# Softmax row shift in the attention phase: one Vector pass with an accumulator on negated scores instead of a maximum reduction and a separate add

A Trainium2 kernel in raw Bass, reviewed for correctness before it was run.

## The reference

~~~python
import numpy as np
import jax
import jax.numpy as jnp
def _softmax(x, axis=-1):
    return jax.nn.softmax(x, axis=axis)
def _gelu(x):
    return jax.nn.gelu(x, approximate=True)
def _silu(x):
    return jax.nn.silu(x)
def _sigmoid(x):
    return jax.nn.sigmoid(x)
def _layernorm(x, axis=-1, eps=1e-05):
    m = jnp.mean(x, axis=axis, keepdims=True)
    v = jnp.var(x, axis=axis, keepdims=True)
    return (x - m) / jnp.sqrt(v + eps)
def _scatter_add(tgt, idx, src, axis=0):
    return tgt.at[idx].add(src)
def _segment_sum(src, seg, n):
    return jax.ops.segment_sum(src, seg, n)
kernel_name = 'mk_flamingo_gated_d1_seqx_r4_1268f4'
def setup_inputs(seed: int=0):
    np.random.seed(seed)
    _w = jnp.asarray
    def _rec_inputs():
        import jax
        import jax.numpy as jnp
        _rk = jax.random.key(seed)
        x = 0.002226 + 0.9996 * jax.random.normal(jax.random.fold_in(_rk, 1), (32, 112, 256), jnp.float32)
        _lenS = 112 - jax.random.randint(jax.random.fold_in(_rk, 7), (32,), 0, max(1, 112 // 4) + 1, jnp.int32)
        _lenS2 = 375 - jax.random.randint(jax.random.fold_in(_rk, 8), (32,), 0, max(1, 375 // 4) + 1, jnp.int32)
        _ctx_1024P = jax.random.normal(jax.random.fold_in(_rk, 11), (32, 16, 256), jnp.float32)
        _ctx_1024c = jax.random.dirichlet(jax.random.fold_in(_rk, 511), 0.3 * jnp.ones((16,), jnp.float32), (32, 375))
        _ctx_1024t = jnp.einsum('bsk,bkd->bsd', _ctx_1024c, _ctx_1024P)
        _ctx_1024t = _ctx_1024t * jax.lax.rsqrt(jnp.mean(jnp.square(_ctx_1024t)) + 1e-12) * 0.953939
        ctx_1024 = -0.000125008 + 0.999885 * (_ctx_1024t + 0.3 * jax.random.normal(jax.random.fold_in(_rk, 611), (32, 375, 256), jnp.float32))
        _g = jax.random.normal(jax.random.fold_in(_rk, 9001), (2, 1), jnp.float32)
        _g = jnp.sign(_g) * jnp.maximum(jnp.abs(_g), 1.0) + (_g == 0) * 1.0
        g_xattn = _g[0]
        g_ffn = _g[1]
        return (x, ctx_1024, g_xattn, g_ffn)
    x, ctx_1024, g_xattn, g_ffn = _rec_inputs()
    def _L0_xattn_setup():
        import jax, jax.numpy as jnp
        import numpy as np
        EPS = 1e-05
        def layer_norm(x, g, b):
            mu = jnp.mean(x, axis=-1, keepdims=True)
            var = jnp.var(x, axis=-1, keepdims=True)
            return (x - mu) * jax.lax.rsqrt(var + EPS) * g + b
        key = jax.random.key(seed)
        ks = jax.random.split(key, 8)
        dim, heads, dim_head = (256, 16, 64)
        inner = heads * dim_head
        b, n, m = (8, 1024, 64)
        s = dim ** (-0.5)
        return {'x': jax.random.normal(ks[0], (b, n, dim), jnp.float32), 'latents': jax.random.normal(ks[1], (b, m, dim), jnp.float32), 'ln_m_g': jnp.ones((dim,), jnp.float32), 'ln_m_b': jnp.zeros((dim,), jnp.float32), 'ln_l_g': jnp.ones((dim,), jnp.float32), 'ln_l_b': jnp.zeros((dim,), jnp.float32), 'Wq': jax.random.normal(ks[2], (dim, inner), jnp.float32) * s, 'Wkv': jax.random.normal(ks[3], (dim, 2 * inner), jnp.float32) * s, 'Wout': jax.random.normal(ks[4], (inner, dim), jnp.float32) * s}
    _L0_xattn_all = _L0_xattn_setup()
    _L0_xattn_in = {k: v for k, v in _L0_xattn_all.items() if k in ('ln_m_g', 'ln_m_b', 'ln_l_g', 'ln_l_b', 'Wq', 'Wkv', 'Wout')}
    del _L0_xattn_all
    def _L0_ffn_setup():
        import jax, jax.numpy as jnp
        import numpy as np
        TOP_K = 2
        key = jax.random.key(seed)
        ks = jax.random.split(key, 6)
        B, S, D, F, E = (2, 512, 256, 1024, 8)
        sd = 1.0 / np.sqrt(D)
        sf = 1.0 / np.sqrt(F)
        return {'x': jax.random.normal(ks[0], (B, S, D), jnp.float32), 'gate_w': jax.random.normal(ks[1], (D, E), jnp.float32) * sd, 'w1': jax.random.normal(ks[2], (E, D, F), jnp.float32) * sd, 'b1': jax.random.normal(ks[3], (E, F), jnp.float32) * 0.01, 'w2': jax.random.normal(ks[4], (E, F, D), jnp.float32) * sf, 'b2': jax.random.normal(ks[5], (E, D), jnp.float32) * 0.01}
    _L0_ffn_all = _L0_ffn_setup()
    _L0_ffn_in = {k: v for k, v in _L0_ffn_all.items() if k in ('gate_w', 'w1', 'b1', 'w2', 'b2')}
    del _L0_ffn_all
    return {'x': x, 'ctx_1024': ctx_1024, 'g_xattn': g_xattn, 'g_ffn': g_ffn, 'L0_xattn_ln_m_g': _L0_xattn_in['ln_m_g'], 'L0_xattn_ln_m_b': _L0_xattn_in['ln_m_b'], 'L0_xattn_ln_l_g': _L0_xattn_in['ln_l_g'], 'L0_xattn_ln_l_b': _L0_xattn_in['ln_l_b'], 'L0_xattn_Wq': _L0_xattn_in['Wq'], 'L0_xattn_Wkv': _L0_xattn_in['Wkv'], 'L0_xattn_Wout': _L0_xattn_in['Wout'], 'L0_ffn_gate_w': _L0_ffn_in['gate_w'], 'L0_ffn_w1': _L0_ffn_in['w1'], 'L0_ffn_b1': _L0_ffn_in['b1'], 'L0_ffn_w2': _L0_ffn_in['w2'], 'L0_ffn_b2': _L0_ffn_in['b2']}
def reference(x, ctx_1024, g_xattn, g_ffn, L0_xattn_ln_m_g, L0_xattn_ln_m_b, L0_xattn_ln_l_g, L0_xattn_ln_l_b, L0_xattn_Wq, L0_xattn_Wkv, L0_xattn_Wout, L0_ffn_gate_w, L0_ffn_w1, L0_ffn_b1, L0_ffn_w2, L0_ffn_b2):
    import jax
    import jax.numpy as jnp
    def _L0_xattn_ref(x, latents, ln_m_g, ln_m_b, ln_l_g, ln_l_b, Wq, Wkv, Wout):
        import jax, jax.numpy as jnp
        import numpy as np
        EPS = 1e-05
        def layer_norm(x, g, b):
            mu = jnp.mean(x, axis=-1, keepdims=True)
            var = jnp.var(x, axis=-1, keepdims=True)
            return (x - mu) * jax.lax.rsqrt(var + EPS) * g + b
        heads, dim_head = (16, 64)
        scale = dim_head ** (-0.5)
        x = layer_norm(x, ln_m_g, ln_m_b)
        lat = layer_norm(latents, ln_l_g, ln_l_b)
        b, m, _ = lat.shape
        q = lat @ Wq
        kv_input = jnp.concatenate([x, lat], axis=1)
        kv = kv_input @ Wkv
        k, v = jnp.split(kv, 2, axis=-1)
        def split_heads(t):
            return t.reshape(t.shape[0], t.shape[1], heads, dim_head).transpose(0, 2, 1, 3)
        q, k, v = (split_heads(q), split_heads(k), split_heads(v))
        dots = jnp.einsum('bhid,bhjd->bhij', q, k) * scale
        attn = jax.nn.softmax(dots, axis=-1)
        out = jnp.einsum('bhij,bhjd->bhid', attn, v)
        out = out.transpose(0, 2, 1, 3).reshape(b, m, heads * dim_head)
        return out @ Wout
    def _L0_ffn_ref(x, gate_w, w1, b1, w2, b2):
        import jax, jax.numpy as jnp
        import numpy as np
        TOP_K = 2
        B, S, D = x.shape
        T = B * S
        xf = x.reshape(T, D)
        gate_scores = jax.nn.softmax(xf @ gate_w, axis=-1)
        topk_scores, topk_idx = jax.lax.top_k(gate_scores, TOP_K)
        topk_scores = topk_scores / jnp.sum(topk_scores, axis=-1, keepdims=True)
        h = jax.nn.gelu(jnp.einsum('td,edf->etf', xf, w1) + b1[:, None, :], approximate=False)
        y = jnp.einsum('etf,efd->etd', h, w2) + b2[:, None, :]
        tok = jnp.arange(T)
        y_sel = y[topk_idx.T, tok[None, :]]
        out = jnp.einsum('kt,ktd->td', topk_scores.T, y_sel)
        return out.reshape(B, S, D)
    x = x + jnp.tanh(g_xattn[0]) * _L0_xattn_ref(ctx_1024, _layernorm(x, axis=-1), L0_xattn_ln_m_g, L0_xattn_ln_m_b, L0_xattn_ln_l_g, L0_xattn_ln_l_b, L0_xattn_Wq, L0_xattn_Wkv, L0_xattn_Wout)
    x = x + jnp.tanh(g_ffn[0]) * _L0_ffn_ref(_layernorm(x, axis=-1), L0_ffn_gate_w, L0_ffn_w1, L0_ffn_b1, L0_ffn_w2, L0_ffn_b2)
    return x
_drawn_inputs = setup_inputs
def setup_inputs(seed=0):
    import zlib
    import numpy as np
    out = dict(_drawn_inputs(seed))
    spreads = {'L0_xattn_ln_m_g': (1.0, 0.2),
     'L0_xattn_ln_m_b': (0.0, 0.1),
     'L0_xattn_ln_l_g': (1.0, 0.2),
     'L0_xattn_ln_l_b': (0.0, 0.1)}
    factors = {'L0_ffn_b1': 8.0, 'L0_ffn_b2': 8.0}
    for name, (base, spread) in spreads.items():
        noise = np.random.default_rng([zlib.crc32(name.encode()), seed]).standard_normal(out[name].shape)
        drawn = base * np.exp(spread * noise) if base else spread * noise
        out[name] = jnp.asarray(drawn.astype(out[name].dtype))
    for name, factor in factors.items():
        out[name] = (out[name] * factor).astype(out[name].dtype)
    return out
~~~

## The kernel before

This version passed the check below.

Parts that the change does not touch are left out, as marked.

~~~python
import concourse.bass as bass
from concourse import mybir
from contextlib import ExitStack
F32 = mybir.dt.float32
F32R = mybir.dt.float32r
F16 = mybir.dt.float16
I32 = mybir.dt.int32
U32 = mybir.dt.uint32
ALU = mybir.AluOpType
ACT = mybir.ActivationFunctionType
AX = mybir.AxisListType
NB, LQ, LC, D = 32, 112, 375, 256
H, DH = 16, 64
LK = LC + LQ
LKP = LK + LK % 2
KD = D // 128
CT, CP = 3, LC // 3
NP = H // 2
KT = 4
INNER = H * DH
E, TOPK, F = 8, 2, 1024
EPS = 1e-5
ROWS = 256
TILES = (NB * LQ * TOPK + E * (ROWS - 1)) // ROWS
X_SCALE = 1024.0
P_SHIFT = 14 * 0.6931471805599453
V_SCALE = 2.0 ** -23
PS = 4
LAG = 4
def span(t):
    return t // NP, t % NP
STEPS = range(-3 * NP, NB * NP + 3 * NP)
PAIRS = NB * NP
# ... lines 34 to 47 left out
UNITS = [u for t in STEPS for u in units_of(t)]
UNIT_NUMBER = {u: n for n, u in enumerate(UNITS)}
def attention(nc, x, ctx_in, g_x, ln_m_g, ln_m_b, ln_l_g, ln_l_b, wq, wkv, wout, gate_w, x2_out, xn_out, top_v, top_i, ident, w1, w2, peaks):
    with ExitStack() as st:
        sb = lambda name, shape, dt=F32: st.enter_context(nc.sbuf_tensor(name, shape, dt))
        sem = lambda name: st.enter_context(nc.semaphore(name))
        bank = lambda name: st.enter_context(nc.psum_tensor(name, [128, 512], F32))
        wkv_hi = sb("wkv_hi", [128, KD, 2 * INNER], F16)
        wkv_lo = sb("wkv_lo", [128, KD, 2 * INNER], F16)
        wq_hi = sb("wq_hi", [128, KD, INNER], F16)
        wq_lo = sb("wq_lo", [128, KD, INNER], F16)
        wout_hi = sb("wout_hi", [128, NP, D], F16)
        wout_lo = sb("wout_lo", [128, NP, D], F16)
        gate_sb = sb("gate_sb", [128, KD, E])
        affine = sb("affine", [128, 4, KD])
# ... lines 63 to 69 left out
        scale_i = sb("att_scale_i", [128, 2, 4], I32)
        scale = scale_i[:, 0].bitcast(F32)
        inverse = scale_i[:, 1].bitcast(F32)
        undo = sb("att_undo", [128, 6])
        ctx_sb = sb("ctx_sb", [128, 2, CT, D])
        x_sb = sb("x_sb", [128, 2, D])
        norm_sb = sb("norm_sb", [128, CT + 1, D])
        stats = sb("stats", [128, CT + 1, 6])
        moments = sb("moments", [128, CT + 1, 2])
        rstd = sb("rstd", [128, 2, CT + 1])
        half = sb("half", [128, CT + 1])
        eps = sb("eps", [128, CT + 1])
        kv_f = sb("kv_f", [128, KD, LKP])
        kv_hi = sb("kv_hi", [128, 2, KD, LKP], F16)
        kv_lo = sb("kv_lo", [128, 2, KD, LKP], F16)
        q_hi = sb("q_hi", [128, NP, LQ], F32R)
        q_lo = sb("q_lo", [128, NP, LQ], F32R)
        k_hi = sb("k_hi", [128, NP, LKP], F32R)
        k_lo = sb("k_lo", [128, NP, LKP], F32R)
        v_sb = sb("v_sb", [128, 2, KT, H, 2, DH], F16)
        p_f = sb("p_f", [128, 2, 2, 512])
        p_parts = sb("p_parts", [128, PS, 2, 2, 512], F16)
        pt_sb = sb("pt_sb", [128, PS, 16 * LQ + 16], F16)
        neg_max = sb("neg_max", [128, 2, 4])
        shift = sb("shift", [128, 2, 4])
        row_sum = sb("row_sum", [128, 4, 4])
        inv_sum = sb("inv_sum", [128, 4, 4])
        o_sum = sb("o_sum", [128, 2, 4, DH])
        o_f = sb("o_f", [128, 2, 4, DH])
        o_parts = sb("o_parts", [128, 2, 2, INNER], F16)
        ot_sb = sb("ot_sb", [128, 2, 16 * LQ + 16], F16)
        res_sb = sb("res_sb", [128, 2, D])
        x2_sb = sb("x2_sb", [128, 2, D])
        xn_sb = sb("xn_sb", [128, 2, D])
        stats2 = sb("stats2", [128, 6])
        moments2 = sb("moments2", [128, 2])
        rstd2 = sb("rstd2", [128, 2])
        xnt_sb = sb("xnt_sb", [128, KD, LQ])
        logits_sb = sb("logits_sb", [128, E])
        max_v = sb("max_v", [128, 8])
        max_i = sb("max_i", [128, 8], U32)
        w_part = sb("w_part", [128, 2, 512])
        scores_ps = [bank(f"scores_ps{n}") for n in range(4)]
        proj_ps = [bank("proj_ps0"), bank("proj_ps1")]
        pv_ps = bank("pv_ps")
        tail_ps = bank("tail_ps")
        w_loaded = sem("w_loaded"); wq_loaded = sem("wq_loaded"); wout_loaded = sem("wout_loaded"); small_loaded = sem("small_loaded")
        part_loaded = sem("part_loaded"); peak_done = sem("peak_done"); set_up = sem("set_up"); tanh_done = sem("tanh_done")
        scale_step = sem("scale_step"); peaks_moved = sem("att_peaks_moved"); scales_ready = sem("att_scales_ready")
        w_high = sem("att_w_high"); w_ready = sem("w_ready"); v_cleared = sem("v_cleared")
        ctx_loaded = [sem("ctx_loaded0"), sem("ctx_loaded1")]
        res_loaded = [sem("res_loaded0"), sem("res_loaded1")]
        stats_done = sem("stats_done"); moments_done = sem("moments_done"); pool_step = sem("pool_step")
        norm_done = sem("norm_done")
        proj_done = sem("proj_done")
        kq_high = sem("kq_high"); kq_low = sem("kq_low"); v_high = sem("v_high"); v_low = sem("v_low")
        kv_affine = sem("kv_affine"); kvhi_done = sem("kvhi_done"); kvlo_done = sem("kvlo_done")
        scores_done = sem("scores_done"); max_done = sem("max_done"); bias_done = sem("bias_done"); exp_done = sem("exp_done")
        p_high = sem("p_high"); p_low = sem("p_low"); p_moved = [sem(f"p_moved{n}") for n in range(PS)]
        pv_done = sem("pv_done"); inv_done = sem("inv_done"); o_summed = sem("o_summed"); o_scaled = sem("o_scaled"); o_high = sem("o_high"); o_low = sem("o_low")
        o_moved = [sem("o_moved0"), sem("o_moved1")]
        out_done = sem("out_done"); x2_done = sem("x2_done"); stats2_done = sem("stats2_done"); rstd2_done = sem("rstd2_done")
        xn_done = sem("xn_done"); xnt_done = sem("xnt_done"); xnt_copied = sem("xnt_copied"); logits_done = sem("logits_done")
        logits_copied = sem("logits_copied"); top_done = sem("top_done"); stored = [sem("stored0"), sem("stored1")]
        block = st.enter_context(nc.Block())
        v_flat = v_sb[:, :, :, :, :, :].rearrange("p a b c e d -> p (a b c e d)").bitcast(F32)
        stage = v_flat[:, 0:KD * 2 * INNER].rearrange("p (k n) -> p k n", k=KD)
        stage_q = v_flat[:, KD * 2 * INNER:KD * 3 * INNER].rearrange("p (k n) -> p k n", k=KD)
        stage_out = v_flat[:, KD * 3 * INNER:KD * 3 * INNER + NP * D].rearrange("p (j n) -> p j n", j=NP)
        def unit_ready(kind, index):
            n = UNIT_NUMBER[kind, index]
            return n + 1, proj_ps[n % 2]
        def kq_count(kind, index):
            if kind == "K":
                b, j = span(index)
                return 10 * b + j + 1 + (1 if j >= 4 else 0)
            b, h = index // 2, index % 2
            return 10 * b + (5 if h == 0 else 10)
        def out_batch(t, step):
            b, j = span(t - step)
            return b if j == 0 and is_batch(b) else None
        POOL_BASE, POOL_COUNT = 7 + PS + 2, 4
# ... lines 152 to 154 left out
        def _(sp):
# ... lines 156 to 162 left out
            for n, a in enumerate((ln_m_g, ln_m_b, ln_l_g, ln_l_b)):
                sp.dma_start(affine[:, n, :], a.rearrange("(k p) -> p k", p=128), allow_slow_non_contiguous=True).then_inc(small_loaded, 16)
            sp.dma_start(tanh_g[:, :], g_x.partition_broadcast(128)).then_inc(small_loaded, 16)
            sp.dma_start(gate_sb[:, :, :], gate_w.rearrange("(k p) e -> p k e", p=128)).then_inc(small_loaded, 16)
# ... lines 167 to 169 left out
            for t in STEPS:
                b, j = span(t)
                for p in (t - 2, t - 1):
                    if t % 2 == 1 or not is_pair(p):
                        continue
                    s = p % PS
                    sp.wait_ge(p_low, 2 * p + 2)
                    if p >= PS:
                        sp.wait_ge(pv_done, p - PS + 1)
# ... lines 179 to 215 left out
        def _(pool):
# ... lines 217 to 219 left out
            pool.affine_select(out=ident[:, :], in_=ident[:, :], compare_op=ALU.not_equal, fill=1.0, base=0,
                               pattern=[[-1, 128]], channel_multiplier=1).then_inc(pool_step, 1)
            pool.memset(kv_f[:, :, LK:LKP], 0.0).then_inc(pool_step, 1)
            pool.memset(ones[:, :], 1.0).then_inc(pool_step, 1)
            pool.memset(moments[:, :, :], 1.0).then_inc(pool_step, 1)
# ... lines 225 to 227 left out
            for s in range(PS):
                pool.memset(p_parts[0:LQ, s, :, :, LK:512], 0.0).then_inc(pool_step, 1)
            pool.memset(pt_sb[:, :, 16 * LQ:], 0.0).then_inc(pool_step, 1)
            pool.memset(ot_sb[:, :, 16 * LQ:], 0.0).then_inc(pool_step, 1)
            pool.wait_ge(pool_step, POOL_BASE)
            pool.sem_inc(set_up, 1)
            def p_low_of(p):
                for h in range(2):
                    pool.wait_ge(p_high, 2 * p + h + 1)
                    pool.tensor_tensor(p_parts[0:LQ, p % PS, h, 1, 0:LK], p_f[0:LQ, p % 2, h, 0:LK], p_parts[0:LQ, p % PS, h, 0, 0:LK], ALU.subtract).then_inc(p_low, 1)
            def o_low_of(g):
                b, n = g // 4, g % 4
                pool.wait_ge(o_high, g + 1)
                pool.tensor_tensor(o_parts[0:LQ, b % 2, 1, 4 * DH * n:4 * DH * (n + 1)], o_f[0:LQ, g % 2].rearrange("p h d -> p (h d)"),
                                   o_parts[0:LQ, b % 2, 0, 4 * DH * n:4 * DH * (n + 1)], ALU.subtract).then_inc(o_low, 1)
            for t in STEPS:
                b, j = span(t)
# ... lines 245 to 247 left out
                if t % 2 == 0 and 0 <= g < PAIRS // 2:
                    pool.wait_ge(o_summed, g + 1)
                    pool.wait_ge(inv_done, g + 1)
                    if g >= 2:
                        pool.wait_ge(o_high, g - 1)
                    pool.tensor_tensor(o_f[0:LQ, g % 2], o_sum[0:LQ, g % 2], inv_sum[0:LQ, g % 4, :, None].broadcast_to((LQ, 4, DH)), ALU.mult).then_inc(o_scaled, 1)
                if t % 2 == 0 and is_pair(t - 1):
                    p_low_of(t - 1)
# ... lines 256 to 285 left out
                    pool.wait_ge(v_cleared, 1)
                if t == -1:
                    pool.wait_ge(w_ready, 4)
                    pool.wait_ge(kvlo_done, 4)
                    pool.wait_ge(pool_step, subtracted(2))
                    pool.memset(v_sb[96:128, 1, KT - 1], 0.0).then_inc(v_cleared, 1)
                    pool.wait_ge(v_cleared, 2)
                ob = out_batch(t, NP + 15)
                if ob is not None:
                    pool.wait_ge(stats2_done, 2 * ob + 2)
                    pool.tensor_tensor(rstd2[0:LQ, 0:1], moments2[0:LQ, 1:2], eps[0:LQ, 0:1], ALU.add).then_inc(rstd2_done, 1)
                    pool.wait_ge(rstd2_done, 2 * ob + 1)
                    pool.tensor_tensor(rstd2[0:LQ, 1:2], rstd2[0:LQ, 0:1], half[0:LQ, 0:1], ALU.pow).then_inc(rstd2_done, 1)
        @block.scalar
        def _(act):
            act.wait_ge(small_loaded, 16 * 6)
            act.activation(tanh_g[:, :], tanh_g[:, :], ACT.Tanh).then_inc(tanh_done, 1)
            act.wait_ge(scales_ready, 1)
            for k in range(KD):
                act.activation(wkv_hi[:, k], stage[:, k], ACT.Copy, scale=scale[:, 0:1]).then_inc(w_high, 1)
            def exponential(p, h):
                if h == 0:
                    act.wait_ge(bias_done, p + 1)
                    if p >= 2:
                        act.wait_ge(p_low, 2 * (p - 2) + 2)
                n = 2 * (p % 2) + h
                act.activation(p_f[0:LQ, p % 2, h, 0:LK], scores_ps[n][0:LQ, 0:LK], ACT.Exp, bias=shift[0:LQ, p // 2 % 2, n:n + 1],
                               accum_out=row_sum[0:LQ, p // 2 % 4, n:n + 1]).then_inc(exp_done, 1)
            def p_high_of(p):
                if p >= PS:
                    act.wait_ge(p_moved[p % PS], 16 * (p // PS))
                for h in range(2):
                    act.wait_ge(exp_done, 2 * p + h + 1)
                    act.activation(p_parts[0:LQ, p % PS, h, 0, 0:LK], p_f[0:LQ, p % 2, h, 0:LK], ACT.Copy).then_inc(p_high, 1)
            for t in STEPS:
                b, j = span(t)
                qb = b if j == 0 else b + 1
                if t == -NP - 2:
                    act.activation(wq_hi[:, :, :], stage_q, ACT.Copy, scale=scale[:, 1:2]).then_inc(w_high, 1)
                    act.activation(wout_hi[:, :, :], stage_out, ACT.Copy, scale=scale[:, 2:3]).then_inc(w_high, 1)
                if t == 0:
                    act.wait_ge(set_up, 2)
                if j in (0, 4) and is_batch(qb):
                    n = 1 if j == 0 else 0
                    done, ps = unit_ready("Q", 2 * qb + n)
                    act.wait_ge(proj_done, done)
                    act.activation(q_hi[:, 4 * n:4 * n + 4], ps[:, 0:4 * LQ].rearrange("p (m q) -> p m q", m=4), ACT.Copy,
                                   scale=undo[:, 0:1]).then_inc(kq_high, 1)
                if t % 2 == 0 and is_pair(t - 1):
                    p_high_of(t - 1)
# ... lines 336 to 351 left out
                if is_pair(t + NP):
# ... lines 353 to 356 left out
                    if b in (-1, 0) and j == 0:
                        act.wait_ge(v_cleared, b + 2)
                    act.activation(v_sb[0:rows, (b + 1) % 2, c, 8 * half_:8 * half_ + 8, 0], ps[0:rows, :].rearrange("p (n d) -> p n d", d=DH),
                                   ACT.Copy, scale=V_SCALE).then_inc(v_high, 1)
                g = (t - LAG - 2) // 2
                if t % 2 == 0 and 0 <= g < PAIRS // 2:
                    ob, n = g // 4, g % 4
                    act.wait_ge(o_scaled, g + 1)
                    if n == 0 and ob >= 2:
                        act.wait_ge(o_moved[ob % 2], 16 * (ob // 2))
                    act.activation(o_parts[0:LQ, ob % 2, 0, 4 * DH * n:4 * DH * (n + 1)], o_f[0:LQ, g % 2].rearrange("p h d -> p (h d)"), ACT.Copy).then_inc(o_high, 1)
                if t % 2 == 0 and is_pair(t):
                    exponential(t, 1)
# ... lines 370 to 372 left out
        def _(dve):
# ... lines 374 to 379 left out
            def weight_scales():
                flat = lambda a: a.rearrange("p k n -> p (k n)")
                dve.wait_ge(small_loaded, 16 * 6)
                dve.tensor_reduce(peak[:, 3:4], affine[:, 0:4:2, :], AX.XY, ALU.max, apply_absolute_value=True)
                dve.tensor_reduce(peak[:, 4:5], affine[:, 1:4:2, :], AX.XY, ALU.max, apply_absolute_value=True)
                dve.wait_ge(w_loaded, 32)
                dve.tensor_reduce(peak[:, 0:1], flat(stage), AX.X, ALU.max, apply_absolute_value=True)
                dve.wait_ge(wq_loaded, 16)
                dve.tensor_reduce(peak[:, 1:2], flat(stage_q), AX.X, ALU.max, apply_absolute_value=True)
                dve.wait_ge(wout_loaded, 16)
                then(dve.tensor_reduce(peak[:, 2:3], flat(stage_out), AX.X, ALU.max, apply_absolute_value=True))
                dve.sem_inc(peaks_moved, 1)
                dve.wait_ge(peaks_moved, 2)
                then(dve.tensor_reduce(peak_t[:, :], tail_ps[0:5, 0:128], AX.X, ALU.max))
                then(dve.tensor_scalar(peak_diag[:, :], ident[0:5, 0:5], peak_t[:, :], None, ALU.mult))
                dve.sem_inc(peaks_moved, 1)
                dve.wait_ge(peaks_moved, 4)
                then(dve.tensor_copy(peak_e[:, :], tail_ps[:, 128:133]))
                then(dve.scalar_tensor_tensor(out=peak_e[:, 3:4], in0=peak_e[:, 3:4], scalar=16.0, in1=peak_e[:, 4:5], op0=ALU.mult, op1=ALU.add))
                then(dve.tensor_scalar(exponent[:, 0], peak_e[:, 0:4].bitcast(I32), 23, None, ALU.arith_shift_right))
                then(dve.tensor_scalar(exponent[:, 1], exponent[:, 0], -1.0, 268.0, ALU.mult, ALU.add))
                then(dve.tensor_scalar(exponent[:, 2], exponent[:, 1], 156.0, None, ALU.min))
                then(dve.tensor_scalar(exponent[:, 3], exponent[:, 2], -1.0, 254.0, ALU.mult, ALU.add))
                then(dve.tensor_scalar(scale_i[:, :, :], exponent[:, 2:4], float(2 ** 23), None, ALU.mult))
                dve.sem_inc(scales_ready, 1)
                then(dve.tensor_scalar(affine[:, :, :].rearrange("p a k -> p (a k)"), affine[:, :, :].rearrange("p a k -> p (a k)"), scale[:, 3:4], None, ALU.mult))
                then(dve.tensor_tensor(undo[:, 2:3], inverse[:, 3:4], inverse[:, 0:1], ALU.mult))
                then(dve.tensor_scalar(undo[:, 3:4], undo[:, 2:3], inverse[:, 2:3], 1.0 / V_SCALE, ALU.mult, ALU.mult))
                then(dve.tensor_scalar(undo[:, 4:5], undo[:, 2:3], inverse[:, 3:4], float(DH) ** -0.5, ALU.mult, ALU.mult))
                then(dve.tensor_scalar(undo[:, 0:1], undo[:, 4:5], inverse[:, 1:2], None, ALU.mult))
                dve.wait_ge(tanh_done, 1)
                then(dve.tensor_scalar(undo[:, 1:2], undo[:, 3:4], tanh_g[:, :], None, ALU.mult))
                dve.sem_inc(scales_ready, 1)
            def split_kv_weights():
                for k in range(KD):
                    dve.wait_ge(w_high, k + 1)
                    dve.scalar_tensor_tensor(out=wkv_lo[:, k], in0=stage[:, k], scalar=scale[:, 0:1], in1=wkv_hi[:, k], op0=ALU.mult, op1=ALU.subtract).then_inc(w_ready, 1)
            def split_q_weights():
                dve.wait_ge(w_high, 3)
                dve.scalar_tensor_tensor(out=wq_lo[:, :, :], in0=stage_q, scalar=scale[:, 1:2], in1=wq_hi[:, :, :], op0=ALU.mult, op1=ALU.subtract).then_inc(w_ready, 1)
            def split_out_weights():
                dve.wait_ge(w_high, 4)
                dve.scalar_tensor_tensor(out=wout_lo[:, :, :], in0=stage_out, scalar=scale[:, 2:3], in1=wout_hi[:, :, :], op0=ALU.mult, op1=ALU.subtract).then_inc(w_ready, 1)
            def maximum(p, h):
                n = 2 * (p % 2) + h
                dve.wait_ge(scores_done, 2 * p + h + 1)
                dve.tensor_reduce(neg_max[0:LQ, p // 2 % 2, n:n + 1], scores_ps[n][0:LQ, 0:LK], AX.X, ALU.max, negate=True).then_inc(max_done, 1)
            def bias(p):
                n = 2 * (p % 2)
                dve.wait_ge(max_done, 2 * p + 2)
                dve.tensor_scalar(shift[0:LQ, p // 2 % 2, n:n + 2], neg_max[0:LQ, p // 2 % 2, n:n + 2], P_SHIFT, None, ALU.add).then_inc(bias_done, 1)
            for t in STEPS:
                b, j = span(t)
                nb = b + 2
                if t == -3 * NP + 2:
                    weight_scales()
                if t == -NP - 3:
                    split_kv_weights()
                if t == -NP + 2:
                    split_q_weights()
                if t == -2:
                    split_out_weights()
                qb = b if j == 0 else b + 1
                if j in (0, 4) and is_batch(qb):
                    n = 1 if j == 0 else 0
                    done, ps = unit_ready("Q", 2 * qb + n)
                    dve.wait_ge(kq_high, kq_count("Q", 2 * qb + n))
                    dve.scalar_tensor_tensor(out=q_lo[:, 4 * n:4 * n + 4], in0=ps[:, 0:4 * LQ].rearrange("p (m q) -> p m q", m=4), scalar=undo[:, 0:1],
                                             in1=q_hi[:, 4 * n:4 * n + 4].bitcast(F32), op0=ALU.mult, op1=ALU.subtract).then_inc(kq_low, 1)
                if t % 2 == 0 and is_pair(t):
                    maximum(t, 0)
                    maximum(t, 1)
                    maximum(t + 1, 0)
                    bias(t)
                    maximum(t + 1, 1)
                    bias(t + 1)
                if is_pair(t + NP):
                    done, ps = unit_ready("K", t + NP)
                    dve.wait_ge(kq_high, kq_count("K", t + NP))
                    dve.tensor_tensor(k_lo[:, j], ps[:, 0:LKP], k_hi[:, j].bitcast(F32), ALU.subtract).then_inc(kq_low, 1)
                    done, ps = unit_ready("V", t + NP)
                    dve.wait_ge(v_high, t + NP + 1)
                    c, half_ = j % KT, j // KT
                    rows = 128 if c < KT - 1 else LKP - 128 * (KT - 1)
                    v_of = lambda a: v_sb[0:rows, (b + 1) % 2, c, 8 * half_:8 * half_ + 8, a]
                    dve.scalar_tensor_tensor(out=v_of(1), in0=ps[0:rows, :].rearrange("p (n d) -> p n d", d=DH), scalar=V_SCALE, in1=v_of(0),
                                             op0=ALU.mult, op1=ALU.subtract).then_inc(v_low, 1)
                if j in (2, 4) and is_batch(nb):
                    k = (j - 2) // 2
                    done, ps = unit_ready("T", 2 * nb + k)
                    dve.wait_ge(proj_done, done)
                    if nb >= 1:
                        dve.wait_ge(kvlo_done, 2 * nb + k - 1)
                    dve.tensor_scalar(kv_f[:, k, 0:LC], ps[:, 0:LC], affine[:, 0, k:k + 1], affine[:, 1, k:k + 1], ALU.mult, ALU.add)
                    dve.tensor_scalar(kv_f[:, k, LC:LK], ps[:, LC:LK], affine[:, 2, k:k + 1], affine[:, 3, k:k + 1], ALU.mult, ALU.add).then_inc(kv_affine, 1)
                nb = b + 3
                if j == 0 and is_batch(nb):
# ... lines 477 to 482 left out
                if ob is not None:
# ... lines 484 to 486 left out
                    if ob >= 2:
                        dve.wait_ge(stored[s], 32 * (ob // 2))
                    dve.scalar_tensor_tensor(out=x2_sb[0:LQ, s], in0=tail_ps[0:LQ, 0:D], scalar=undo[0:LQ, 1:2], in1=res_sb[0:LQ, s],
                                             op0=ALU.mult, op1=ALU.add).then_inc(x2_done, 1)
                    dve.wait_ge(x2_done, ob + 1)
# ... lines 492 to 500 left out
                if t % 2 == 1 and 0 <= g < PAIRS // 2:
                    dve.wait_ge(exp_done, 4 * g + 4)
                    dve.reciprocal(inv_sum[0:LQ, g % 4], row_sum[0:LQ, g % 4]).then_inc(inv_done, 1)
                    dve.wait_ge(pv_done, 2 * g + 2)
                    if g >= 2:
                        dve.wait_ge(o_scaled, g - 1)
                    dve.tensor_reduce(o_sum[0:LQ, g % 2], pv_ps[0:LQ, :].rearrange("p (h a d) -> p h d a", h=4, a=2), AX.X, ALU.add).then_inc(o_summed, 1)
                if j == 1 and is_batch(nb):
                    dve.wait_ge(stats_done, (CT + 1) * (nb + 1))
# ... lines 510 to 515 left out
                if j == 5 and is_batch(b):
                    dve.wait_ge(part_loaded, 32 * (b + 1))
                    dve.tensor_reduce(peaks[:, b], w_part[:, :, :], AX.X, ALU.max, apply_absolute_value=True).then_inc(peak_done, 1)
                ob = out_batch(t, 3 * NP + 3)
                if ob is not None:
# ... lines 521 to 523 left out
                if ob is not None:
                    dve.wait_ge(logits_copied, ob + 1)
                    dve.max(max_v[0:LQ, :], logits_sb[0:LQ, :]).then_inc(top_done, 1)
                    dve.wait_ge(top_done, 2 * ob + 1)
                    dve.max_index(max_i[0:LQ, :], max_v[0:LQ, :], logits_sb[0:LQ, :]).then_inc(top_done, 1)
# ... lines 529 to 532 left out
        def _(pe):
# ... lines 534 to 536 left out
            pe.wait_ge(peaks_moved, 3)
            nc.tensor.matmul(tail_ps[:, 128:133], ones[0:5, :], peak_diag[:, :], start=True, stop=True).then_inc(peaks_moved, 1)
            def take(kind, index):
                n = UNIT_NUMBER[kind, index]
# ... lines 541 to 556 left out
            for t in STEPS:
                b, j = span(t)
                s1 = (b + 1) % 2
                if t % 2 == 0 and is_pair(t):
# ... lines 561 to 564 left out
                    if t >= 2:
                        pe.wait_ge(exp_done, 2 * t)
                    for p in (t, t + 1):
                        for n, (qq, kk) in enumerate(((q_hi, k_hi), (q_hi, k_lo), (q_lo, k_hi))):
                            for h in range(2):
                                rows = slice(64 * h, 64 * h + 64)
                                last = nc.tensor.matmul(scores_ps[2 * (p % 2) + h][0:LQ, 0:LKP], qq[rows, p % NP], kk[rows, p % NP], start=(n == 0), stop=(n == 2))
                                if n == 2:
                                    last.then_inc(scores_done, 1)
                if is_pair(t + NP):
                    if j == 0:
# ... lines 576 to 587 left out
                if is_pair(p):
# ... lines 589 to 595 left out
                    for h in range(2):
# ... lines 597 to 599 left out
                        for a, c in ((0, 0), (1, 0), (1, 1), (1, 2), (1, 3), (0, 1), (0, 2), (0, 3)):
                            if a == 0:
                                last = nc.tensor.matmul(pv_ps[:, at:at + 128], block_of(0, c), v_sb[:, sv, c, n].rearrange("p a d -> p (a d)"), start=(c == 0), stop=(c == KT - 1))
                            else:
                                last = nc.tensor.matmul(pv_ps[:, at:at + DH], block_of(1, c), v_sb[:, sv, c, n, 0], start=False, stop=False)
                    last.then_inc(pv_done, 1)
                ob = out_batch(t, NP + 13)
# ... lines 607 to 629 left out
                if j in (2, 4) and is_batch(b + 2):
# ... lines 631 to 634 left out
                    for n in range(CT):
                        nc.tensor.transpose(ps[:, n * CP:(n + 1) * CP], norm_sb[0:CP, n, k * 128:(k + 1) * 128], ident[0:CP, 0:CP])
                    nc.tensor.transpose(ps[:, LC:LK], norm_sb[0:LQ, CT, k * 128:(k + 1) * 128], ident[0:LQ, 0:LQ]).then_inc(proj_done, 1)
                if j in (3, 7) and is_batch(b + 1):
                    n = (j - 3) // 4
# ... lines 640 to 642 left out
                    for m in range(4):
                        i = 4 * n + m
                        last = three(ps[:, m * LQ:(m + 1) * LQ], lambda a, k: (wq_hi, wq_lo)[a][:, k, i * 128:i * 128 + 128],
                                     lambda c, k: (kv_hi, kv_lo)[c][:, s1, k, LC:LK])
                    last.then_inc(proj_done, 1)
def routed_ffn(nc, g_x, w1, b1, w2, b2, x2_in, xn_in, out, y_rows, top_v, top_i, peaks):
    NTOK = NB * TOPK
    with ExitStack() as st:
        sb = lambda name, shape, dt=F32: st.enter_context(nc.sbuf_tensor(name, shape, dt))
        sem = lambda name: st.enter_context(nc.semaphore(name))
        bank = lambda name: st.enter_context(nc.psum_tensor(name, [128, 512], F32))
        KF = F // 128
        w1_hi = sb("w1_hi", [128, KD, E, F], F16)
        w1_lo = sb("w1_lo", [128, KD, E, F], F16)
        w2_hi = sb("w2_hi", [128, KF, E, D], F16)
        w2_lo = sb("w2_lo", [128, KF, E, D], F16)
        space = sb("space", [128, NB + 4, D])
        N_HALF = 2 * TILES
        halves_of = lambda a, n: a.rearrange("p s n -> p (s n)").bitcast(F16)[:, 0:NTOK * n].rearrange("p (k b n) -> p k b n", k=TOPK, n=n)
        low_hot = halves_of(space[:, 0:NTOK // 4], 128)
        high_hot = halves_of(space[:, NTOK // 4:NB + 4], N_HALF)
# ... lines 664 to 666 left out
        GB, NG = 2, 4
        GROUPS = NB // GB
        y_in = space[:, 0:16].rearrange("p (s k b) d -> p s k b d", s=NG, k=TOPK)
        x2_sb, o_sb = (space[:, at:at + 8].rearrange("p (s b) d -> p s b d", s=NG) for at in (16, 24))
        stage = sb("stage", [128, 2, 2048])
        g_parts = stage[:, :, :].rearrange("p s n -> p (s n)").bitcast(F16).rearrange("p (s a m c n) -> p s a m c n", s=2, a=2, m=4, c=2)
        g_hi, g_lo = g_parts[:, :, 0], g_parts[:, :, 1]
        b1_rows = sb("b1_rows", [E * KF, 128])
        b1_sb = sb("b1_sb", [128, E, KF])
        b2_sb = sb("b2_sb", [128, E, D])
        xt_hi = sb("xt_hi", [128, 2, KD, ROWS], F16)
        xt_lo = sb("xt_lo", [128, 2, KD, ROWS], F16)
        ident2 = sb("ident2", [128, 128])
        peak = sb("peak", [128, 3])
# ... lines 681 to 684 left out
        scale_i = sb("scale_i", [128, 2, 3], I32)
        scale = scale_i[:, 0].bitcast(F32)
        inverse = scale_i[:, 1].bitcast(F32)
        undo = sb("undo", [128, 2])
        onehot = sb("onehot", [128, E, TOPK, NB])
        member = sb("member", [128, E, NB])
# ... lines 691 to 756 left out
        UNIT_COUNT = 4 * E
# ... lines 758 to 771 left out
        def scale_of(u):
            kind = u % 4 // 2
            return scale[:, kind:kind + 1]
        def expert(engine, t, offset):
            at = bass.ds(t(1, offset), 1) if t.i is not None else slice(t.at + offset, t.at + offset + 1)
# ... lines 777 to 811 left out
        def _(pool):
# ... lines 813 to 819 left out
            pool.iota(tile_no[:, :], pattern=[[1, TILES]], base=0, channel_multiplier=0,
                      allow_small_or_imprecise_dtypes=True).then_inc(made, 1)
            pool.iota(columns[:, :], pattern=[[1, 128]], base=0, channel_multiplier=0,
                      allow_small_or_imprecise_dtypes=True).then_inc(made, 1)
            pool.iota(token_no[:, :, :], pattern=[[0, 2], [LQ, NB // 2]], base=1, channel_multiplier=1,
                      allow_small_or_imprecise_dtypes=True).then_inc(made, 1)
            pool.iota(spare_row[:, :], pattern=[[128, 2 * TILES]], base=TOPK * NB * LQ + 1, channel_multiplier=1,
                      allow_small_or_imprecise_dtypes=True).then_inc(made, 1)
            pool.wait_ge(made, 8)
            def split_low(units):
# ... lines 830 to 857 left out
        def _(act):
            act.wait_ge(tanh_loaded, 16)
            act.activation(tanh_f[:, :], tanh_f[:, :], ACT.Tanh).then_inc(act_done, 1)
            act.wait_ge(ratio_ready, 1)
            act.activation(ratio[0:LQ, 1], ratio[0:LQ, 0], ACT.Exp).then_inc(act_done, 1)
            act.wait_ge(scales_ready, 1)
            for u in range(UNIT_COUNT):
                act.wait_ge(weights_loaded[u % 4], (u // 4 + 1) * 16)
                high = act.activation(split(u, 0), staged(u), ACT.Copy, scale=scale_of(u))
                if u % 4 == 3:
                    act.activation(staged(u), staged(u), ACT.Copy, scale=scale_of(u)).then_inc(w_high, 1)
                else:
                    high.then_inc(w_high, 1)
            def body(t):
                if t.has(1):
                    e1 = expert(act, t, 1)
                    for m in range(4):
# ... lines 875 to 877 left out
                        for c in range(2):
                            last = act.activation(g_sb[:, m % 2, c], h_ps[m][:, c * ROWS:c * ROWS + ROWS], ACT.Gelu,
                                                  bias=b1_sb[:, bass.ds(e1, 1), m * 2 + c:m * 2 + c + 1].rearrange("p o c -> p (o c)"), scale=undo[:, 0:1])
                        last.then_inc(gelu_done, 1)
            tiles(act, body)
        @block.vector
        def _(dve):
# ... lines 885 to 897 left out
            L = slice(0, LQ)
# ... lines 899 to 995 left out
            def split_hidden(t, m):
                s = (t.at + 1) % 2
                dve.wait_ge(gelu_done, t(4, 4 + m + 1))
                if t.at >= 1:
                    dve.wait_ge(y_done, t(1))
                dve.tensor_scalar(g_hi[:, s, m], g_sb[:, m % 2], scale[:, 2:3], None, ALU.mult).then_inc(g_high, 1)
                dve.wait_ge(g_high, t(4, 4 + m + 1))
                dve.scalar_tensor_tensor(out=g_lo[:, s, m], in0=g_sb[:, m % 2], scalar=scale[:, 2:3], in1=g_hi[:, s, m], op0=ALU.mult, op1=ALU.subtract).then_inc(g_ready, 1)
            def body(t):
                if t.has(1):
# ... lines 1006 to 1037 left out
        def _(pe):
# ... lines 1039 to 1042 left out
            pe.wait_ge(peaks_moved, 3)
            nc.tensor.matmul(small_ps[:, 384:387], ones[0:3, :], peak_diag[:, :], start=True, stop=True).then_inc(peaks_moved, 1)
            pe.wait_ge(counted, 1)
            rows = member[0:LQ, :, :].rearrange("p e b -> p (e b)")
            nc.tensor.matmul(small_ps[0:LQ, 0:E * NB], before_me[0:LQ, 0:LQ], rows, start=True, stop=True)
            nc.tensor.matmul(small_ps[0:LQ, E * NB:2 * E * NB], ones[0:LQ, 0:LQ], rows, start=True, stop=True).then_inc(counted, 1)
            for k in range(TOPK):
                for h in range(2):
# ... lines 1051 to 1060 left out
            PARTS = ((0, 0), (0, 1), (1, 0))
# ... lines 1062 to 1100 left out
def program(nc, x, ctx, g_x, g_f, ln_m_g, ln_m_b, ln_l_g, ln_l_b, wq, wkv, wout, gate_w, w1, b1, w2, b2, out):
    dram = lambda name, shape: nc.dram_tensor(name, shape, F32).ap()
# ... lines 1103 to 1105 left out
    with ExitStack() as st:
        top_v = st.enter_context(nc.sbuf_tensor("top_v", [128, NB, TOPK], F32))
        top_i = st.enter_context(nc.sbuf_tensor("top_i", [128, NB, TOPK], U32))
        peaks = st.enter_context(nc.sbuf_tensor("peaks", [128, NB, 2], F32))
        with ExitStack() as inner:
            ident = inner.enter_context(nc.sbuf_tensor("ident", [128, 128], F32))
            attention(nc, x, ctx, g_x, ln_m_g, ln_m_b, ln_l_g, ln_l_b, wq, wkv, wout, gate_w, x2_dram, xn_dram, top_v, top_i, ident, w1, w2, peaks)
        routed_ffn(nc, g_f, w1, b1, w2, b2, x2_dram, xn_dram, out, y_rows, top_v, top_i, peaks)
_INS = ['x', 'ctx_1024', 'g_xattn', 'g_ffn', 'L0_xattn_ln_m_g', 'L0_xattn_ln_m_b', 'L0_xattn_ln_l_g', 'L0_xattn_ln_l_b',
        'L0_xattn_Wq', 'L0_xattn_Wkv', 'L0_xattn_Wout', 'L0_ffn_gate_w', 'L0_ffn_w1', 'L0_ffn_b1', 'L0_ffn_w2', 'L0_ffn_b2']
_OUTS = [((NB, LQ, D), 'float32')]
def kernel(**inputs):
# ... lines 1118 to 1123 left out
    for name in _INS:
        a = _np.ascontiguousarray(inputs[name])
        arrays[f"in_{name}_dram"] = a
        args.append(nc.dram_tensor(f"in_{name}_dram", a.shape, _mybir.dt.from_np(a.dtype), kind="ExternalInput").ap())
    for i, (shape, dtype) in enumerate(_OUTS):
        dt = _mybir.dt.from_np(_np.dtype(dtype))
        args.append(nc.dram_tensor(f"out_{i}_dram", shape, dt, kind="ExternalOutput").ap())
# ... lines 1131 to 1135 left out
~~~

## The change

The kernel needs `P_SHIFT - max(score)` per query row as the bias of the exponential. The change negates q through its undo factor, so that PSUM holds negated scores. One `tensor_scalar` per score bank then adds `P_SHIFT` and takes the row minimum through `accum_out`, writing the finished bias straight into `shift`. The exponential restores the sign with `scale=-1.0`, and each head waits only for its own bias, so the separate bias instructions and their semaphore chain disappear.

~~~diff
--- before.py
+++ after.py
@@ -89,9 +89,9 @@
         v_sb = sb("v_sb", [128, 2, KT, H, 2, DH], F16)
         p_f = sb("p_f", [128, 2, 2, 512])
         p_parts = sb("p_parts", [128, PS, 2, 2, 512], F16)
         pt_sb = sb("pt_sb", [128, PS, 16 * LQ + 16], F16)
-        neg_max = sb("neg_max", [128, 2, 4])
+        passed = sb("passed", [128, 4, LK], F16)
         shift = sb("shift", [128, 2, 4])
         row_sum = sb("row_sum", [128, 4, 4])
         inv_sum = sb("inv_sum", [128, 4, 4])
         o_sum = sb("o_sum", [128, 2, 4, DH])
@@ -123,9 +123,9 @@
         norm_done = sem("norm_done")
         proj_done = sem("proj_done")
         kq_high = sem("kq_high"); kq_low = sem("kq_low"); v_high = sem("v_high"); v_low = sem("v_low")
         kv_affine = sem("kv_affine"); kvhi_done = sem("kvhi_done"); kvlo_done = sem("kvlo_done")
-        scores_done = sem("scores_done"); max_done = sem("max_done"); bias_done = sem("bias_done"); exp_done = sem("exp_done")
+        scores_done = sem("scores_done"); shift_done = sem("shift_done"); exp_done = sem("exp_done")
         p_high = sem("p_high"); p_low = sem("p_low"); p_moved = [sem(f"p_moved{n}") for n in range(PS)]
         pv_done = sem("pv_done"); inv_done = sem("inv_done"); o_summed = sem("o_summed"); o_scaled = sem("o_scaled"); o_high = sem("o_high"); o_low = sem("o_low")
         o_moved = [sem("o_moved0"), sem("o_moved1")]
         out_done = sem("out_done"); x2_done = sem("x2_done"); stats2_done = sem("stats2_done"); rstd2_done = sem("rstd2_done")
@@ -303,14 +303,13 @@
             act.wait_ge(scales_ready, 1)
             for k in range(KD):
                 act.activation(wkv_hi[:, k], stage[:, k], ACT.Copy, scale=scale[:, 0:1]).then_inc(w_high, 1)
             def exponential(p, h):
-                if h == 0:
-                    act.wait_ge(bias_done, p + 1)
-                    if p >= 2:
-                        act.wait_ge(p_low, 2 * (p - 2) + 2)
+                act.wait_ge(shift_done, 2 * p + h + 1)
+                if h == 0 and p >= 2:
+                    act.wait_ge(p_low, 2 * (p - 2) + 2)
                 n = 2 * (p % 2) + h
-                act.activation(p_f[0:LQ, p % 2, h, 0:LK], scores_ps[n][0:LQ, 0:LK], ACT.Exp, bias=shift[0:LQ, p // 2 % 2, n:n + 1],
+                act.activation(p_f[0:LQ, p % 2, h, 0:LK], scores_ps[n][0:LQ, 0:LK], ACT.Exp, bias=shift[0:LQ, p // 2 % 2, n:n + 1], scale=-1.0,
                                accum_out=row_sum[0:LQ, p // 2 % 4, n:n + 1]).then_inc(exp_done, 1)
             def p_high_of(p):
                 if p >= PS:
                     act.wait_ge(p_moved[p % PS], 16 * (p // PS))
@@ -404,9 +403,9 @@
                 dve.sem_inc(scales_ready, 1)
                 then(dve.tensor_scalar(affine[:, :, :].rearrange("p a k -> p (a k)"), affine[:, :, :].rearrange("p a k -> p (a k)"), scale[:, 3:4], None, ALU.mult))
                 then(dve.tensor_tensor(undo[:, 2:3], inverse[:, 3:4], inverse[:, 0:1], ALU.mult))
                 then(dve.tensor_scalar(undo[:, 3:4], undo[:, 2:3], inverse[:, 2:3], 1.0 / V_SCALE, ALU.mult, ALU.mult))
-                then(dve.tensor_scalar(undo[:, 4:5], undo[:, 2:3], inverse[:, 3:4], float(DH) ** -0.5, ALU.mult, ALU.mult))
+                then(dve.tensor_scalar(undo[:, 4:5], undo[:, 2:3], inverse[:, 3:4], -float(DH) ** -0.5, ALU.mult, ALU.mult))
                 then(dve.tensor_scalar(undo[:, 0:1], undo[:, 4:5], inverse[:, 1:2], None, ALU.mult))
                 dve.wait_ge(tanh_done, 1)
                 then(dve.tensor_scalar(undo[:, 1:2], undo[:, 3:4], tanh_g[:, :], None, ALU.mult))
                 dve.sem_inc(scales_ready, 1)
@@ -419,16 +418,13 @@
                 dve.scalar_tensor_tensor(out=wq_lo[:, :, :], in0=stage_q, scalar=scale[:, 1:2], in1=wq_hi[:, :, :], op0=ALU.mult, op1=ALU.subtract).then_inc(w_ready, 1)
             def split_out_weights():
                 dve.wait_ge(w_high, 4)
                 dve.scalar_tensor_tensor(out=wout_lo[:, :, :], in0=stage_out, scalar=scale[:, 2:3], in1=wout_hi[:, :, :], op0=ALU.mult, op1=ALU.subtract).then_inc(w_ready, 1)
-            def maximum(p, h):
+            def shifted_minimum(p, h):
                 n = 2 * (p % 2) + h
                 dve.wait_ge(scores_done, 2 * p + h + 1)
-                dve.tensor_reduce(neg_max[0:LQ, p // 2 % 2, n:n + 1], scores_ps[n][0:LQ, 0:LK], AX.X, ALU.max, negate=True).then_inc(max_done, 1)
-            def bias(p):
-                n = 2 * (p % 2)
-                dve.wait_ge(max_done, 2 * p + 2)
-                dve.tensor_scalar(shift[0:LQ, p // 2 % 2, n:n + 2], neg_max[0:LQ, p // 2 % 2, n:n + 2], P_SHIFT, None, ALU.add).then_inc(bias_done, 1)
+                dve.tensor_scalar(passed[0:LQ, n], scores_ps[n][0:LQ, 0:LK], P_SHIFT, None, ALU.add, ALU.min,
+                                  accum_out=shift[0:LQ, p // 2 % 2, n:n + 1]).then_inc(shift_done, 1)
             for t in STEPS:
                 b, j = span(t)
                 nb = b + 2
                 if t == -3 * NP + 2:
@@ -446,14 +442,11 @@
                     dve.wait_ge(kq_high, kq_count("Q", 2 * qb + n))
                     dve.scalar_tensor_tensor(out=q_lo[:, 4 * n:4 * n + 4], in0=ps[:, 0:4 * LQ].rearrange("p (m q) -> p m q", m=4), scalar=undo[:, 0:1],
                                              in1=q_hi[:, 4 * n:4 * n + 4].bitcast(F32), op0=ALU.mult, op1=ALU.subtract).then_inc(kq_low, 1)
                 if t % 2 == 0 and is_pair(t):
-                    maximum(t, 0)
-                    maximum(t, 1)
-                    maximum(t + 1, 0)
-                    bias(t)
-                    maximum(t + 1, 1)
-                    bias(t + 1)
+                    for p in (t, t + 1):
+                        for h in range(2):
+                            shifted_minimum(p, h)
                 if is_pair(t + NP):
                     done, ps = unit_ready("K", t + NP)
                     dve.wait_ge(kq_high, kq_count("K", t + NP))
                     dve.tensor_tensor(k_lo[:, j], ps[:, 0:LKP], k_hi[:, j].bitcast(F32), ALU.subtract).then_inc(kq_low, 1)
~~~

## The check

The check is the build for the chip, then a run in the instruction-level simulator with its race detector on. The run must end, and the outputs must be finite and agree with the reference within bounds. The ways it can end:

A. it passes
B. a data race: two accesses to the same memory (SBUF, PSUM or DRAM) that nothing orders, a PSUM bank conflict among them
C. a semaphore race: a wait that different increments can meet, or an increment or clear that is not ordered with a wait and can change what the wait sees
D. deadlock or hang: instructions wait on each other for ever, whether the build finds the cycle, the simulator stops, or the run times out
E. NaN or inf turns up in an output or on the way
F. wrong values: finite, but they differ from the reference by more than the check allows
G. a read of memory that was never written or still holds another tile's data, or an access out of bounds
H. the build refuses the kernel: no space, an operand or instruction that the hardware rules do not allow, or a check of the builder such as low-precision accumulation
I. the chip stops the program with an error

## The review, before the run

**Sign and algebra.** `-float(DH) ** -0.5` parses as `-(64.0 ** -0.5)` = -0.125, a real number. It goes into `undo[:, 4:5]`, then into `undo[:, 0:1]`. In the code shown, column 0 feeds only `q_hi` (Copy scale) and `q_lo` (`scalar=undo[:, 0:1]`), so both halves of q flip together. `k_lo` is `ps` minus `k_hi` with no undo factor, so K keeps its sign. `undo[:, 1:2]` comes from columns 2 and 3, so the output path keeps its sign too. PSUM holds -s. The accumulator gives min(-s + P_SHIFT) = P_SHIFT - max s, and the activation computes exp(-1·(-s) + shift), as before.

**`shift`.** DVE writes it and ACT reads it as the bias. The increments follow the order (t,0), (t,1), (t+1,0), (t+1,1), so after (p,h) the count is 2p+h+1. This is exactly `act.wait_ge(shift_done, 2 * p + h + 1)`. One engine increments in order, and the total is 512. The slot `p // 2 % 2` comes round four pairs later. That write follows `scores_done` for the later pair, which PE issues after `pe.wait_ge(exp_done, 2 * t)`, so the old reader has finished.

**`passed`.** Four slots are indexed by n, written only by DVE and never read. Slot n is written again at p+2. That write is ordered by the chain shift_done, exp_done, PE's wait, scores_done.

**Score banks.** DVE reads bank n, then ACT reads it. The Trainium skill's PSUM page counts two engines reading one bank and quadrant at once as a collision. Here ACT waits for the increment of the very instruction that read its bank. ACT may now run head 0 while DVE reads head 1, but those are different banks. PE overwrites a bank only after the exponentials.

**`p_f` and `row_sum`.** The `p_low` wait remains at h == 0, where it covers both heads of p-2. `row_sum` has four group slots. The new `shift_done` increment sits at the same place in DVE order, relative to `reciprocal`, as `bias_done` did. Nothing on DVE reads the accumulator result, so a same-engine read after write disappears.

**Deadlock.** DVE still does all four score passes before the K and V splits of the step. ACT waits for no later DVE instruction than before.

**Space.** `passed` takes 4·487·2 = 3896 bytes per partition, and `neg_max` gives back 32. The visible attention tensors sum to roughly 200 KB including `ident`, `top_*`, `peaks` and an allowance for the hidden small ones. The new total is about 205,000 bytes, against about 212,992 usable on trn2 (the skill's SBUF page). Even with padding per tensor it fits. The 3896 bytes are not a multiple of 32, and `ot_sb` lies behind them. However, 24-byte tensors such as `att_undo` already precede `pt_sb`, which points to an allocator that aligns.

**Numerics.** Scores have a spread near 1, so `passed` holds values around 5 to 14, far from fp16 overflow. `shift` is fp32. A bias rounded to fp16 would be off by at most about 2^-8, and normalisation by `row_sum` cancels any common factor. P stays near 2^14, below the fp16 limit.

**Shapes.** Output and input are both [112, 487]. The input is fp32 PSUM and the output is fp16 in SBUF, where narrow writes are allowed. The odd slot pitch of 974 bytes is aligned for fp16.

**Leftovers.** No visible line still names `neg_max`, `max_done` or `bias_done`. `POOL_BASE` = 7 + PS + 2 is consistent with the visible Pool memsets and `affine_select` plus three hidden memsets, without a `neg_max` clear.

**Least trusted place.** This is `tensor_scalar(passed..., P_SHIFT, None, ALU.add, ALU.min, accum_out=...)`. It relies on op1 acting as the reduction when the second scalar is None, and on min being accepted there. The skill confirms that `tensor_scalar` has an accumulator form. An accumulator seeded with 0 would give shift 0 here, and the softmax would still come out right after normalisation.

Chances: A 0.88, B 0.02, C 0.01, D 0.01, E 0.01, F 0.03, G 0.01, H 0.03, I 0.00.
Forecast: A

## The result

The version passed the check. It also gave the right result on a Trainium2 chip.

## An earlier try

An earlier version of this change failed with a data race:

~~~text
RaceCondition: Single-core race (core 0)
WRITE(passed) without proper synchronization with prior op WRITE(passed) which is DVE instruction #75, but this WRITE is only synchronized with DVE instructions through #72.
Prior Instruction I-8098 : DVE TensorScalarPtr wait:S[scores_done]>=1 out=[dt.float16@passed_set:[[487, 112], [1, 487]], dt.float32@shift_set:[[8, 112], [1, 1]]] in=[dt.float32@scores_ps0_set:[[512, 112], [1, 487]], 9.704060527839234] op0=AluOpType.add reverse0=False op1=AluOpType.min reverse1=False apply_transpose=False is_tensor_scalar_addr=False is_scalar_tensor_tensor=False is_tensor_tensor_scan=False negate_second_output=False  update:S[shift_done]++1
Current Instruction I-8100 : DVE TensorScalarPtr wait:S[scores_done]>=2 out=[dt.float16@passed_set:[[487, 112], [1, 487]], dt.float32@shift_set+1:[[8, 112], [1, 1]]] in=[dt.float32@scores_ps1_set:[[512, 112], [1, 487]], 9.704060527839234] op0=AluOpType.add reverse0=False op1=AluOpType.min reverse1=False apply_transpose=False is_tensor_scalar_addr=False is_scalar_tensor_tensor=False is_tensor_tensor_scan=False negate_second_output=False  update:S[shift_done]++1
~~~

From that version to this one:

~~~diff
--- before.py
+++ after.py
@@ -84,19 +84,19 @@
         kv_lo = sb("kv_lo", [128, 2, KD, LKP], F16)
         q_hi = sb("q_hi", [128, NP, LQ], F32R)
         q_lo = sb("q_lo", [128, NP, LQ], F32R)
         k_hi = sb("k_hi", [128, NP, LKP], F32R)
         k_lo = sb("k_lo", [128, NP, LKP], F32R)
         v_sb = sb("v_sb", [128, 2, KT, H, 2, DH], F16)
         p_f = sb("p_f", [128, 2, 2, 512])
         p_parts = sb("p_parts", [128, PS, 2, 2, 512], F16)
         pt_sb = sb("pt_sb", [128, PS, 16 * LQ + 16], F16)
-        passed = sb("passed", [128, LK], F16)
+        passed = sb("passed", [128, 4, LK], F16)
         shift = sb("shift", [128, 2, 4])
         row_sum = sb("row_sum", [128, 4, 4])
         inv_sum = sb("inv_sum", [128, 4, 4])
         o_sum = sb("o_sum", [128, 2, 4, DH])
         o_f = sb("o_f", [128, 2, 4, DH])
         o_parts = sb("o_parts", [128, 2, 2, INNER], F16)
         ot_sb = sb("ot_sb", [128, 2, 16 * LQ + 16], F16)
         res_sb = sb("res_sb", [128, 2, D])
         x2_sb = sb("x2_sb", [128, 2, D])
@@ -416,19 +416,19 @@
             def split_q_weights():
                 dve.wait_ge(w_high, 3)
                 dve.scalar_tensor_tensor(out=wq_lo[:, :, :], in0=stage_q, scalar=scale[:, 1:2], in1=wq_hi[:, :, :], op0=ALU.mult, op1=ALU.subtract).then_inc(w_ready, 1)
             def split_out_weights():
                 dve.wait_ge(w_high, 4)
                 dve.scalar_tensor_tensor(out=wout_lo[:, :, :], in0=stage_out, scalar=scale[:, 2:3], in1=wout_hi[:, :, :], op0=ALU.mult, op1=ALU.subtract).then_inc(w_ready, 1)
             def shifted_minimum(p, h):
                 n = 2 * (p % 2) + h
                 dve.wait_ge(scores_done, 2 * p + h + 1)
-                dve.tensor_scalar(passed[0:LQ, :], scores_ps[n][0:LQ, 0:LK], P_SHIFT, None, ALU.add, ALU.min,
+                dve.tensor_scalar(passed[0:LQ, n], scores_ps[n][0:LQ, 0:LK], P_SHIFT, None, ALU.add, ALU.min,
                                   accum_out=shift[0:LQ, p // 2 % 2, n:n + 1]).then_inc(shift_done, 1)
             for t in STEPS:
                 b, j = span(t)
                 nb = b + 2
                 if t == -3 * NP + 2:
                     weight_scales()
                 if t == -NP - 3:
                     split_kv_weights()
                 if t == -NP + 2:
~~~

## Why

The place that decides is the scratch output `passed`. `tensor_scalar` writes its full elementwise result there, although only `accum_out` is wanted. Nothing reads `passed`, yet every call writes it, four times per even step that holds a pair.

The earlier try had one slot, `passed = sb("passed", [128, LK], F16)`. Its report names two DVE writes, one waiting for `scores_done>=1` and the next for `scores_done>=2`. Since the wait is `2 * p + h + 1`, these are p = 0, h = 0 and p = 0, h = 1. Both waits are on PE's matmuls, and neither says that the preceding DVE instruction has finished. The detector therefore reported write after write on `passed`, although both instructions sit on one engine and the bytes are dead.

With `passed[0:LQ, n]` and `n = 2 * (p % 2) + h`, the four calls of a step write slots 0, 1, 2 and 3. Slot n comes round again at pair p + 2. This chain orders the two writes:

- The old write increments `shift_done` to 2p + h + 1.
- `act.wait_ge(shift_done, 2 * p + h + 1)` holds that head's exponential, which then increments `exp_done`.
- Before the matmuls of the next even step, PE runs `pe.wait_ge(exp_done, 2 * t)`. This covers both heads of every pair below t.
- Those matmuls raise `scores_done`, for which the new DVE write waits.

So four is exactly the number of DVE writes to `passed` between two turns of the chain. Two slots indexed by h alone would put (t, 0) and (t + 1, 0) in the same bytes with no `exp_done` between them. By the same reasoning that would be reported again (not run).

`shift` is covered by the same chain. Its slot `p // 2 % 2` is reused four pairs later, and by then `exp_done >= 2 * t` has shown that the old readers finished. The wait now stands before each head's exponential. Had it stayed under `if h == 0` with a count of 2p + 1, head 1 could read its bias before the write (not run).

In the score banks, ACT reads bank n only after the increment of the DVE instruction that read it. DVE may meanwhile read the next bank, which is a different PSUM tensor. PE overwrites a bank only after `exp_done`.

The sign flips in two places that must agree. `-float(DH) ** -0.5` is -0.125 and reaches `q_hi` and `q_lo` through `undo[:, 0:1]`, so PSUM holds -s. The minimum of -s + P_SHIFT is P_SHIFT - max s, and `scale=-1.0` restores s inside the exponential. Without `scale=-1.0` the weights would favour the lowest scores (not run).

The earlier report shows `op0=AluOpType.add`, `op1=AluOpType.min`, the immediate 9.704 and two outputs, fp16 `passed` and fp32 `shift`. The builder had therefore already accepted this operand form. The pass then shows that its values serve the softmax.

The evidence does not settle how the accumulator is seeded, or whether its values are rounded to fp16 first. Softmax normalisation can hide a common factor in a row. Nor does it show whether the single-slot version would give wrong output on a chip.

## On a chip

The version also gave the right result on a Trainium2 chip, so for these inputs little stays open. What one right result cannot show is the accumulator's exact seed and rounding, because division by `row_sum` cancels a common error in the shift; this rests on the code. Whether unordered writes to the unread `passed` would do harm on a chip rests on nothing shown.

## The review in hindsight

The forecast was right. The step that decided it is in the `passed` paragraph: "That write is ordered by the chain shift_done, exp_done, PE's wait, scores_done." The review did not dismiss the buffer because it is never read. It asked when each slot is written again and found the path through ACT and PE. The earlier try shows that this was the sensitive place.

One weakness is real but did not matter. The review closed the four-slot case without saying that the count of four is needed: no semaphore orders the four DVE writes of one step among themselves, so by the reasoning above fewer slots would be reported (only one slot was run). It gave the least trust to the operand form of `tensor_scalar` instead.

The remark that a zero-seeded accumulator "would still come out right after normalisation" was stated without working out what an unshifted P does to the fp16 split. No run is known to show that case.

## What to carry to other kernels

When a reduction is taken through `accum_out`, treat the unwanted elementwise output as a real buffer. Count its writes between two turns of the semaphore chain, give it at least that many slots, and check that the chain orders each slot's next write after its last one. The race detector reported two unordered writes from one engine even to bytes that nobody reads, and a wait on another engine's semaphore orders them only if the increment it waits for came after that engine had waited, directly or through other engines, for the earlier write.
